# A change to a kernel

A Trainium2 kernel in raw Bass. Each change is traced through the code before it is run; then its result is given, and at the end why.

## The inputs

From the reference program:

~~~python
kernel_name = 'mk_adaln_ffn_d1_seqx_r8_4db4c5'
_drawn_inputs = setup_inputs
def setup_inputs(seed: int=0):
    np.random.seed(seed)
    _w = jnp.asarray
    def _rec_inputs():
        import jax
        import jax.numpy as jnp
        _rk = jax.random.key(seed)
        x = -7.109e-05 + 0.9999 * jax.random.normal(jax.random.fold_in(_rk, 1), (64, 32, 512), jnp.float32)
        _lenS = 32 - jax.random.randint(jax.random.fold_in(_rk, 7), (64,), 0, max(1, 32 // 4) + 1, jnp.int32)
        _lenS2 = 32 - jax.random.randint(jax.random.fold_in(_rk, 8), (64,), 0, max(1, 32 // 4) + 1, jnp.int32)
        itok_B_0_15 = jax.random.randint(jax.random.fold_in(_rk, 11), (64,), 0, 16, jnp.int32)
        return (x, itok_B_0_15)
    x, itok_B_0_15 = _rec_inputs()
    def _L0_cond_setup():
        import jax, jax.numpy as jnp
        import numpy as np
        B, C, T = (64, 32, 512)
        S, D = (16, 32)
        key = jax.random.key(seed)
        k1, k2, k3 = jax.random.split(key, 3)
        x = jax.random.normal(k1, (B, C, T), dtype=jnp.float32)
        condition = jax.random.randint(k2, (B,), 0, S, dtype=jnp.int64)
        bound = float(np.sqrt(6.0 / C))
        weights = jax.random.uniform(k3, (S, C, D), dtype=jnp.float32, minval=-bound, maxval=bound)
        return {'x': x, 'condition': condition, 'weights': weights}
    _L0_cond_all = _L0_cond_setup()
    _L0_cond_in = {k: v for k, v in _L0_cond_all.items() if k in ('weights',)}
    del _L0_cond_all
    def _L0_ffn_setup():
        import jax, jax.numpy as jnp
        import numpy as np
        BATCH, TOK, DIM, OUT = (4, 256, 512, 512)
        E, R, TOP_K = (8, 16, 2)
        SCALING = 16.0 / R
        key = jax.random.key(seed)
        ks = jax.random.split(key, 6)
        return {'x': jax.random.normal(ks[0], (BATCH, TOK, DIM), dtype=jnp.float32), 'W_base': jax.random.normal(ks[1], (OUT, DIM), dtype=jnp.float32) / np.sqrt(DIM), 'b_base': jax.random.normal(ks[2], (OUT,), dtype=jnp.float32) * 0.01, 'W_gate': jax.random.normal(ks[3], (E, DIM), dtype=jnp.float32) * 0.01, 'A': jax.random.normal(ks[4], (E, R, DIM), dtype=jnp.float32) / np.sqrt(DIM), 'B': jax.random.normal(ks[5], (OUT, OUT // OUT * R * 0 + R), dtype=jnp.float32)[None].repeat(E, 0) * 0.0 + jax.random.normal(ks[5], (E, OUT, R), dtype=jnp.float32) * 0.02}
    _L0_ffn_all = _L0_ffn_setup()
    _L0_ffn_in = {k: v for k, v in _L0_ffn_all.items() if k in ('W_base', 'b_base', 'W_gate', 'A', 'B')}
    del _L0_ffn_all
    return {'x': x, 'itok_B_0_15': itok_B_0_15, 'L0_cond_weights': _L0_cond_in['weights'], 'L0_ffn_W_base': _L0_ffn_in['W_base'], 'L0_ffn_b_base': _L0_ffn_in['b_base'], 'L0_ffn_W_gate': _L0_ffn_in['W_gate'], 'L0_ffn_A': _L0_ffn_in['A'], 'L0_ffn_B': _L0_ffn_in['B']}
def setup_inputs(seed=0):
    import zlib
    import numpy as np
    out = dict(_drawn_inputs(seed))
    spreads = {}
    factors = {'L0_ffn_b_base': 8.0}
    for name, (base, spread) in spreads.items():
        noise = np.random.default_rng([zlib.crc32(name.encode()), seed]).standard_normal(out[name].shape)
        drawn = base * np.exp(spread * noise) if base else spread * noise
        out[name] = jnp.asarray(drawn.astype(out[name].dtype))
    for name, factor in factors.items():
        out[name] = (out[name] * factor).astype(out[name].dtype)
    return out
~~~

## The kernel

This version passes the check below.

~~~python
import concourse.bass as bass
from concourse import mybir
from contextlib import ExitStack
def adaln_ffn_kernel(
    nc: bass.Bass,
    x: bass.AP,
    cond: bass.AP,
    cond_w: bass.AP,
    w_all: bass.AP,
    b_lora: bass.AP,
    bias: bass.AP,
    out: bass.AP,
):
    f32 = mybir.dt.float32
    f32r = mybir.dt.float32r
    bf16 = mybir.dt.bfloat16
    i32 = mybir.dt.int32
    u32 = mybir.dt.uint32
    ALU = mybir.AluOpType
    ACT = mybir.ActivationFunctionType
    AXIS = mybir.AxisListType
    P = 128
    BATCHES, C, D = x.shape
    Q = P // C
    TILES = BATCHES // Q
    CHUNKS = D // P
    RANKS = b_lora.shape[0]
    E = w_all.shape[1] - D - RANKS
    R = RANKS // E
    OUT = D
    ROWS = cond_w.shape[0]
    K = ROWS // P
    BASE, H, G = OUT // 2, RANKS // 2, E // 2
    HALF = BASE + H
    ALL = 2 * HALF + E
    SIDE = H + BASE + H + E
    LAST = TILES - 1
    ORDER = [(c, n) for c in range(CHUNKS) for n in range(3)]
    FIRST_ORDER = [(0, 0), (0, 1), (0, 2), (1, 0), (1, 2), (2, 0), (1, 1), (2, 2), (2, 1), (3, 0), (3, 2), (3, 1)]
    SHARED_CHUNK = 1
    STEPS = len(ORDER)
    TURN_AT, LORA_AT = 4, 9
    SECOND_MIX_AT = 4
    TAIL = LAST - 1, LAST
    STEPS_BETWEEN = 8
    TAIL_TURN_AT = 6, 9, 6
    PICKED = 2
    PICK_READY = {(0, 0): 1, (0, K // 2): 2, (1, 0): 3}
    WARM_BEFORE, WARM_BEHIND, WARM_BETWEEN, WARM_AFTER = (512, 512, 512, 256), (512, 512), (128,), ((512,), (128,))
    x_tiles = x.rearrange("(t q) c n -> t (q c) n", q=Q)
    out_tiles = out.rearrange("(t q) c n -> t (q c) n", q=Q)
    batch_cond = cond.rearrange("(q c) t -> c q t", c=C)[0, :, :]
    w_chunks = w_all.rearrange("(c p) n -> c p n", p=P)
    ctx = ExitStack()
    with ctx:
        def sb(name, shape, dt=f32):
            return ctx.enter_context(nc.sbuf_tensor(name, shape, dt))
        def ps(name):
            return ctx.enter_context(nc.psum_tensor(name, [P, 512], f32))
        def sem(name):
            return ctx.enter_context(nc.semaphore(name))
        x_sb = sb("x_sb", [P, TILES, D])
        w_raw = sb("w_raw", [P, CHUNKS, ALL])
        w_hi = sb("w_hi", [P, CHUNKS, ALL], f32r)
        w_lo = sb("w_lo", [P, CHUNKS, ALL], f32r)
        b_raw = sb("b_raw", [P, OUT])
        b_hi = sb("b_hi", [P, OUT], f32r)
        b_lo = sb("b_lo", [P, OUT], f32r)
        bias_sb = sb("bias_sb", [P, OUT])
        ones = nc.const_aps.tensor(1.0, [P, 512], bf16)
        ident = sb("ident", [P, P])
        diag_mask = sb("diag_mask", [P, Q, C])
        channel = sb("channel", [P, 1], i32)
        expert_ids = sb("expert_ids", [P, E])
        first_cond = sb("first_cond", [Q, TILES], i32)
        own_row = sb("own_row", [Q, Q])
        own_cond = sb("own_cond", [Q, PICKED, Q], bf16)
        PARTS = 3
        table = sb("table", [P, PARTS, K, C])
        table_parts = table.ap().bitcast(bf16).rearrange("p s k (d h) -> p s k d h", h=2)[:, :, :, :, 1]
        row_less_channel = sb("row_less_channel", [P, K, C])
        pick = sb("pick", [P, PICKED, K, Q, C], bf16)
        cond_sb = sb("cond_sb", [P, TILES], i32)
        row_ids = sb("row_ids", [P, TILES], i32)
        mixw = sb("mixw", [P, TILES, C])
        mix = [sb(f"mix{i}", [P, Q, C]) for i in range(2)]
        y_hi = [sb(f"y_hi{i}", [P, D], f32r) for i in range(2)]
        y_lo = [sb(f"y_lo{i}", [P, D], f32r) for i in range(2)]
        hw = [sb(f"hw{i}", [P, RANKS]) for i in range(2)]
        hwT_hi = [sb(f"hwT_hi{i}", [P, P], f32r) for i in range(2)]
        hwT_lo = [sb(f"hwT_lo{i}", [P, P], f32r) for i in range(2)]
        top = sb("top", [P, 8])
        top_ids = sb("top_ids", [P, 8], u32)
        one_hot = sb("one_hot", [P, 2, E])
        second = sb("second", [P, 1])
        total = sb("total", [P, 1])
        weight = sb("weight", [P, 1])
        route = sb("route", [P, E])
        y_ps = [ps(f"y_ps{i}") for i in range(2)]
        main_ps = [ctx.enter_context(nc.psum_tensor(f"main_ps{i}", [P, 2, 512], f32)) for i in range(2)]
        hwT_ps = [ps(f"hwT_ps{i}") for i in range(2)]
        cond_ps = main_ps[1][:, 1, 0:PICKED * Q].rearrange("p (t q) -> p t q", t=PICKED)
        picked_ps = [main_ps[t][:, 0, 0:PARTS * C].rearrange("p (s d) -> p s d", s=PARTS) for t in range(PICKED)]
        x_landed = [sem(f"x_landed{t}") for t in range(TILES)]
        mixw_landed = [sem(f"mixw_landed{t}") for t in range(PICKED, TILES)]
        first_cond_landed = sem("first_cond_landed")
        cond_landed = sem("cond_landed")
        table_landed = sem("table_landed")
        w_landed = [sem(f"w_landed{c}") for c in range(CHUNKS)]
        b_landed = sem("b_landed")
        bias_landed = sem("bias_landed")
        own_row_ready = sem("own_row_ready")
        row_less_channel_ready = sem("row_less_channel_ready")
        table_part_ready = sem("table_part_ready")
        channel_ready = sem("channel_ready")
        cleared = sem("cleared")
        mask_cleared = sem("mask_cleared")
        mask_ready = sem("mask_ready")
        experts_ready = sem("experts_ready")
        ident_ready = sem("ident_ready")
        own_cond_ready = sem("own_cond_ready")
        cond_spread = sem("cond_spread")
        pick_ready = sem("pick_ready")
        picked = sem("picked")
        first_mixw_ready = sem("first_mixw_ready")
        rows_ready = sem("rows_ready")
        mix_ready = sem("mix_ready")
        xb_ready = sem("xb_ready")
        w_hi_ready = sem("w_hi_ready")
        w_rest_ready = sem("w_rest_ready")
        w_lo_ready = sem("w_lo_ready")
        b_hi_ready = sem("b_hi_ready")
        b_lo_ready = sem("b_lo_ready")
        first_y_done = sem("first_y_done")
        first_y_hi_ready = sem("first_y_hi_ready")
        first_y_lo_ready = sem("first_y_lo_ready")
        y_done = sem("y_done")
        y_hi_ready = sem("y_hi_ready")
        y_lo_ready = sem("y_lo_ready")
        main_done = sem("main_done")
        top_ready = sem("top_ready")
        ids_ready = sem("ids_ready")
        one_hot_ready = sem("one_hot_ready")
        second_ready = sem("second_ready")
        total_ready = sem("total_ready")
        weight_ready = sem("weight_ready")
        hw_ready = sem("hw_ready")
        hwT_done = sem("hwT_done")
        hwT_hi_ready = sem("hwT_hi_ready")
        hwT_lo_ready = sem("hwT_lo_ready")
        base_done = sem("base_done")
        result_ready = sem("result_ready")
        stored = sem("stored")
        def side_sums(t):
            return main_ps[t % 2][:, 1, 0:SIDE]
        def base_sums(t):
            return [main_ps[t % 2][:, 0, 0:BASE], main_ps[t % 2][:, 1, H:H + BASE]]
        def two_runs(of, step, count):
            first = of[:, 0:count]
            return bass.AP(first.tensor, first.offset, [first.ap[0], [step, 2], [1, count]])
        def first_halves():
            for h, bank in enumerate((y_ps[0], hwT_ps[0])):
                f = slice(h * D // 2, (h + 1) * D // 2)
                yield bank[:, 0:D // 2], y_hi[0][:, f], y_lo[0][:, f]
        block = ctx.enter_context(nc.Block())
        @block.sync
        def _(sp):
            def load_x(t):
                sp.dma_start(x_sb[:, t, :], x_tiles[t, :, :]).then_inc(x_landed[t], 16)
            def load_w(c):
                sp.dma_start(w_raw[:, c, :], w_chunks[c, :, :]).then_inc(w_landed[c], 16)
            sp.dma_start(first_cond[:, :], batch_cond).then_inc(first_cond_landed, 16)
            load_x(0)
            load_w(0)
            load_x(1)
            load_w(1)
            load_w(2)
            load_w(3)
            sp.dma_start(b_raw[:, :], b_lora).then_inc(b_landed, 16)
            load_x(2)
            sp.wait_ge(mixw_landed[0], 16)
            sp.dma_start(bias_sb[:, :], bias.to_broadcast([P, OUT])).then_inc(bias_landed, 16)
            load_x(3)
            for t in range(LAST):
                if t + 4 < TILES:
                    sp.wait_ge(y_done, t + 2)
                    load_x(t + 4)
                sp.wait_ge(result_ready, t + 1)
                sp.dma_start(out_tiles[t, :, :], x_sb[:, t, :]).then_inc(stored, 16)
            sp.wait_ge(result_ready, TILES + 1)
            sp.dma_start(out_tiles[LAST, :, 0:BASE], x_sb[:, LAST, 0:BASE]).then_inc(stored, 16)
            sp.wait_ge(stored, 16 * (TILES + 1))
        @block.gpsimd
        def _(pool):
            pool.memset(own_row[:, :], 0.0).then_inc(cleared, 1)
            pool.wait_ge(cleared, 1)
            pool.affine_select(out=own_row[:, :], in_=own_row[:, :], compare_op=ALU.not_equal,
                               fill=float(C), base=0, pattern=[[-1, Q]], channel_multiplier=1)\
                .then_inc(own_row_ready, 1)
            pool.iota(row_less_channel[:, :, :], [[1, K], [-1, C]], base=0, channel_multiplier=K,
                      allow_small_or_imprecise_dtypes=True).then_inc(row_less_channel_ready, 1)
            pool.wait_ge(own_row_ready, 1)
            pool.wait_ge(row_less_channel_ready, 1)
            for q in range(Q):
                last = pool.iota(channel[q * C:(q + 1) * C, :], [[0, 1]], base=0, channel_multiplier=1)
            last.then_inc(channel_ready, 1)
            pool.wait_ge(channel_ready, 1)
            pool.wait_ge(table_part_ready, 1)
            pool.tensor_tensor(table[:, 2, :, :], table[:, 1, :, :], table_parts[:, 1, :, :],
                               ALU.subtract).then_inc(table_part_ready, 1)
            def gather(t):
                pool.indirect_dma_start(mixw[:, t, :], None, cond_w,
                                        bass.IndirectOffsetOnAxis(row_ids[:, t:t + 1], 0))\
                    .then_inc(mixw_landed[t - PICKED], 16)
            pool.wait_ge(rows_ready, 1)
            gather(2)
            gather(3)
            pool.memset(ident[:, :], 0.0).then_inc(cleared, 1)
            pool.wait_ge(cleared, 2)
            pool.affine_select(out=ident[:, :], in_=ident[:, :], compare_op=ALU.not_equal, fill=1.0,
                               base=0, pattern=[[-1, P]], channel_multiplier=1).then_inc(ident_ready, 1)
            pool.iota(expert_ids[:, :], [[1, E]], base=0, channel_multiplier=0,
                      allow_small_or_imprecise_dtypes=True).then_inc(experts_ready, 1)
            for t in range(4, TILES):
                pool.wait_ge(y_done, t - 2)
                gather(t)
        @block.scalar
        def _(act):
            def split_w(c):
                act.wait_ge(w_landed[c], 16)
                n = slice(0, HALF if c == SHARED_CHUNK else ALL)
                act.activation(w_hi[:, c, n], w_raw[:, c, n], ACT.Copy).then_inc(w_hi_ready, 1)
            def split_y(t):
                act.wait_ge(y_done, t + 1)
                if t >= 2:
                    act.wait_ge(main_done, t - 1)
                act.activation(y_hi[t % 2][:, :], y_ps[t % 2][:, :], ACT.Copy).then_inc(y_hi_ready, 1)
            def exp_second(t):
                act.wait_ge(top_ready, t + 1)
                act.activation(second[:, :], top[:, 0:1], ACT.Exp, bias=top[:, 1:2], scale=-1.0)\
                    .then_inc(second_ready, 1)
            def split_hwT(t):
                act.wait_ge(hwT_done, t + 1)
                if t >= 2:
                    act.wait_ge(base_done, t - 1)
                act.activation(hwT_hi[t % 2][:, :], hwT_ps[t % 2][:, 0:P], ACT.Copy)\
                    .then_inc(hwT_hi_ready, 1)
            act.dma_start(table[:, 0, :, :], cond_w.rearrange("(p k) d -> p k d", k=K)).then_inc(table_landed, 16)
            act.dma_start(cond_sb[:, :], cond).then_inc(cond_landed, 16)
            split_w(0)
            for (y, hi, _), done, ready in zip(first_halves(), (first_y_done, y_done),
                                               (first_y_hi_ready, y_hi_ready)):
                act.wait_ge(done, 1)
                act.activation(hi, y, ACT.Copy).then_inc(ready, 1)
            split_w(1)
            split_w(2)
            split_w(3)
            split_y(1)
            act.wait_ge(b_landed, 16)
            act.activation(b_hi[:, :], b_raw[:, :], ACT.Copy).then_inc(b_hi_ready, 1)
            for t in range(1, TILES):
                exp_second(t - 1)
                if t < LAST:
                    split_y(t + 1)
                split_hwT(t - 1)
            exp_second(LAST)
            split_hwT(LAST)
            act.wait_ge(result_ready, TILES)
            act.dma_start(out_tiles[LAST, :, BASE:OUT], x_sb[:, LAST, BASE:OUT]).then_inc(stored, 16)
        @block.vector
        def _(dve):
            dve.memset(diag_mask[:, :, :], 0.0).then_inc(mask_cleared, 1)
            dve.wait_ge(mask_cleared, 1)
            for q in range(Q):
                last = dve.memset(diag_mask[q * C:(q + 1) * C, q, :], 1.0)
            last.then_inc(mask_ready, 1)
            dve.wait_ge(first_cond_landed, 16)
            dve.wait_ge(own_row_ready, 1)
            dve.tensor_tensor(own_cond[:, :, :], own_row[:, :].unsqueeze(1).to_broadcast([Q, PICKED, Q]),
                              first_cond[:, 0:PICKED].unsqueeze(2).to_broadcast([Q, PICKED, Q]),
                              ALU.mult).then_inc(own_cond_ready, 1)
            dve.wait_ge(table_landed, 16)
            dve.tensor_tensor(table[:, 1, :, :], table[:, 0, :, :], table_parts[:, 0, :, :],
                              ALU.subtract).then_inc(table_part_ready, 1)
            dve.wait_ge(row_less_channel_ready, 1)
            dve.wait_ge(cond_spread, 1)
            def compare(t, rows):
                shape = [P, rows.stop - rows.start, Q, C]
                dve.tensor_tensor(pick[:, t, rows, :, :],
                                  cond_ps[:, t, :].unsqueeze(1).unsqueeze(3).to_broadcast(shape),
                                  row_less_channel[:, rows, :].unsqueeze(2).to_broadcast(shape),
                                  ALU.is_equal).then_inc(pick_ready, 1)
            compare(0, slice(0, K // 2))
            compare(0, slice(K // 2, K))
            compare(1, slice(0, K))
            def select(t):
                if t < PICKED:
                    dve.wait_ge(picked, t + 1)
                    dve.tensor_reduce(mixw[:, t, :], picked_ps[t].rearrange("p s d -> p d s"), AXIS.X, ALU.add)\
                        .then_inc(first_mixw_ready, 1)
                    dve.wait_ge(first_mixw_ready, t + 1)
                    dve.wait_ge(mask_ready, 1)
                else:
                    dve.wait_ge(mixw_landed[t - PICKED], 16)
                if t >= 2:
                    dve.wait_ge(y_done, t - 1)
                dve.tensor_tensor(mix[t % 2][:, :, :],
                                  mixw[:, t, :].unsqueeze(1).to_broadcast([P, Q, C]),
                                  diag_mask[:, :, :], ALU.mult).then_inc(mix_ready, 1)
            def low_w(c):
                dve.wait_ge(w_hi_ready, c + 1)
                dve.tensor_tensor(w_lo[:, c, :], w_raw[:, c, :], w_hi[:, c, :].bitcast(f32),
                                  ALU.subtract).then_inc(w_lo_ready, 1)
            def high_w_rest():
                dve.wait_ge(w_landed[SHARED_CHUNK], 16)
                dve.tensor_copy(w_hi[:, SHARED_CHUNK, HALF:ALL], w_raw[:, SHARED_CHUNK, HALF:ALL])\
                    .then_inc(w_rest_ready, 1)
                dve.wait_ge(w_rest_ready, 1)
            def low_b():
                dve.wait_ge(b_hi_ready, 1)
                dve.tensor_tensor(b_lo[:, :], b_raw[:, :], b_hi[:, :].bitcast(f32), ALU.subtract)\
                    .then_inc(b_lo_ready, 1)
            def low_y(t):
                dve.wait_ge(y_hi_ready, t + 1)
                dve.tensor_tensor(y_lo[t % 2][:, :], y_ps[t % 2][:, :], y_hi[t % 2][:, :].bitcast(f32),
                                  ALU.subtract).then_inc(y_lo_ready, 1)
            def route_tile(t, h, logits):
                dve.wait_ge(main_done, t + 1)
                if t >= 1:
                    dve.wait_ge(second_ready, t)
                dve.max(top[:, :], logits).then_inc(top_ready, 1)
                dve.wait_ge(top_ready, t + 1)
                dve.max_index(top_ids[:, :], top[:, :], logits).then_inc(ids_ready, 1)
                dve.wait_ge(ids_ready, t + 1)
                dve.tensor_tensor(one_hot[:, :, :],
                                  expert_ids[:, :].unsqueeze(1).to_broadcast([P, 2, E]),
                                  top_ids[:, 0:2].unsqueeze(2).to_broadcast([P, 2, E]),
                                  ALU.is_equal).then_inc(one_hot_ready, 1)
                dve.wait_ge(second_ready, t + 1)
                dve.tensor_scalar(total[:, :], second[:, :], 1.0, None, ALU.add).then_inc(total_ready, 1)
                dve.wait_ge(one_hot_ready, t + 1)
                if t >= 1:
                    dve.wait_ge(hw_ready, t)
                dve.scalar_tensor_tensor(out=route[:, :], in0=one_hot[:, 1, :], scalar=second[:, 0:1],
                                         in1=one_hot[:, 0, :], op0=ALU.mult, op1=ALU.add)
                dve.wait_ge(total_ready, t + 1)
                dve.reciprocal(weight[:, :], total[:, :]).then_inc(weight_ready, 1)
                dve.wait_ge(weight_ready, t + 1)
                dve.scalar_tensor_tensor(
                    out=hw[t % 2][:, :].rearrange("p (h e r) -> p h e r", h=2, e=G),
                    in0=h.rearrange("p h (e r) -> p h e r", e=G),
                    scalar=weight[:, 0:1],
                    in1=route[:, :].rearrange("p (h e) -> p h e", h=2).unsqueeze(3).to_broadcast([P, 2, G, R]),
                    op0=ALU.mult, op1=ALU.mult).then_inc(hw_ready, 1)
            def low_hwT(t):
                dve.wait_ge(hwT_hi_ready, t + 1)
                dve.tensor_tensor(hwT_lo[t % 2][:, :], hwT_ps[t % 2][:, 0:P], hwT_hi[t % 2][:, :].bitcast(f32),
                                  ALU.subtract).then_inc(hwT_lo_ready, 1)
            def add_bias(t):
                if t == 0:
                    dve.wait_ge(bias_landed, 16)
                dve.wait_ge(y_done, t + 1)
                dve.tensor_tensor(x_sb[:, t, :], x_sb[:, t, :], bias_sb[:, :], ALU.add).then_inc(xb_ready, 1)
            def finish(t, sums):
                tile = x_sb[:, t, :].rearrange("p (h n) -> p h n", h=2)
                dve.tensor_tensor(tile, sums, tile, ALU.add).then_inc(result_ready, 1)
            select(0)
            dve.wait_ge(cond_landed, 16)
            dve.wait_ge(channel_ready, 1)
            dve.scalar_tensor_tensor(out=row_ids[:, :], in0=cond_sb[:, :], scalar=float(C),
                                     in1=channel[:, 0:1].to_broadcast([P, TILES]),
                                     op0=ALU.mult, op1=ALU.add).then_inc(rows_ready, 1)
            select(1)
            low_w(0)
            for (y, hi, lo), have, ready in zip(first_halves(), (first_y_hi_ready, y_hi_ready),
                                                (first_y_lo_ready, y_lo_ready)):
                dve.wait_ge(have, 1)
                dve.tensor_tensor(lo, y, hi.bitcast(f32), ALU.subtract).then_inc(ready, 1)
            high_w_rest()
            low_w(1)
            low_w(2)
            low_w(3)
            low_y(1)
            select(2)
            dve.wait_ge(experts_ready, 1)
            def route_tail(t):
                side = side_sums(t)
                route_tile(t, two_runs(side, H + BASE, H), side[:, SIDE - E:SIDE])
            for t in range(1, LAST):
                before = main_ps[(t - 1) % 2]
                route_tile(t - 1, before[:, :, BASE:HALF], before[:, 1, HALF:HALF + E])
                if t == 1:
                    low_b()
                if t + 2 < TILES:
                    select(t + 2)
                if t < LAST - 1:
                    low_hwT(t - 1)
                    low_y(t + 1)
                else:
                    low_y(t + 1)
                    low_hwT(t - 1)
                if t < LAST - 2:
                    add_bias(t - 1)
                if t == LAST - 3:
                    add_bias(LAST - 3)
                if t == LAST - 2:
                    add_bias(LAST - 2)
                    add_bias(LAST - 1)
                if t == LAST - 1:
                    add_bias(LAST)
                dve.wait_ge(base_done, t)
                dve.wait_ge(xb_ready, t)
                finish(t - 1, before[:, :, 0:BASE])
            route_tail(LAST - 1)
            low_hwT(LAST - 1)
            route_tail(LAST)
            dve.wait_ge(base_done, LAST)
            dve.wait_ge(xb_ready, TILES)
            finish(LAST - 1, two_runs(main_ps[(LAST - 1) % 2].ap().rearrange("p h n -> p (h n)"), 512 + H, BASE))
            low_hwT(LAST)
            for i, half in enumerate((1, 0)):
                n = slice(half * BASE, (half + 1) * BASE)
                dve.wait_ge(base_done, LAST + i + 1)
                dve.tensor_tensor(x_sb[:, LAST, n], base_sums(LAST)[half], x_sb[:, LAST, n],
                                  ALU.add).then_inc(result_ready, 1)
        @block.tensor
        def _(pe):
            def warm_up(columns):
                for n in columns:
                    pe.matmul(hwT_ps[1][:, 0:n], ones[:, 0:P], ones[:, 0:n], start=True, stop=True)
            def mix_tile(t):
                pe.wait_ge(mix_ready, t + 1)
                pe.wait_ge(x_landed[t], 16)
                if t >= 2:
                    pe.wait_ge(y_lo_ready, t - 1)
                for c in range(CHUNKS):
                    f = slice(c * P, (c + 1) * P)
                    dst = y_ps[t % 2][:, f]
                    if t == 0 and c >= CHUNKS // 2:
                        dst = hwT_ps[0][:, (c - CHUNKS // 2) * P:(c - CHUNKS // 2 + 1) * P]
                    last = pe.matmul(dst, x_sb[:, t, f], mix[t % 2][:, :, :], start=True, stop=True)
                    if t == 0 and c == CHUNKS // 2 - 1:
                        last.then_inc(first_y_done, 1)
                last.then_inc(y_done, 1)
            def operands(c, n, t):
                y, w = ((y_hi, w_hi), (y_hi, w_lo), (y_lo, w_hi))[n]
                return y[t % 2][:, c * P:(c + 1) * P], w[:, c, :]
            def main_step(t, i, c, n):
                y, w = operands(c, n, t)
                for half in range(2):
                    n_cols = HALF + half * E
                    last = pe.matmul(main_ps[t % 2][:, half, 0:n_cols], y,
                                     w[:, half * HALF:half * HALF + n_cols],
                                     start=i == 0, stop=i == STEPS - 1)
                if i == STEPS - 1:
                    last.then_inc(main_done, 1)
            def turn(t):
                pe.wait_ge(hw_ready, t + 1)
                if t >= 2:
                    pe.wait_ge(hwT_lo_ready, t - 1)
                pe.transpose(hwT_ps[t % 2][:, 0:P], hw[t % 2][:, :], ident[:, :]).then_inc(hwT_done, 1)
            def lora(t, sums):
                pe.wait_ge(hwT_lo_ready, t + 1)
                for n, (h, w) in enumerate(((hwT_hi, b_hi), (hwT_hi, b_lo), (hwT_lo, b_hi))):
                    for half in range(2):
                        last = pe.matmul(sums[half], h[t % 2][:, :],
                                         w[:, half * BASE:(half + 1) * BASE],
                                         start=False, stop=n == 2, skip_group_check=True)
                last.then_inc(base_done, 1)
            warm_up(WARM_BEFORE)
            pe.wait_ge(own_cond_ready, 1)
            pe.matmul(cond_ps, ones[0:Q, 0:P], own_cond[:, :, :], start=True, stop=True).then_inc(cond_spread, 1)
            warm_up(WARM_BEHIND)
            pe.wait_ge(table_part_ready, PARTS - 1)
            for t in range(PICKED):
                for k in range(K):
                    if (t, k) in PICK_READY:
                        pe.wait_ge(pick_ready, PICK_READY[t, k])
                    last = pe.matmul(picked_ps[t], pick[:, t, k, :, :], table_parts[:, :, k, :],
                                     start=k == 0, stop=k == K - 1)
                    if (t, k) == (0, K // 2 - 1):
                        warm_up(WARM_BETWEEN)
                last.then_inc(picked, 1)
                warm_up(WARM_AFTER[t])
            mix_tile(0)
            mix_tile(1)
            for i, (c, n) in enumerate(FIRST_ORDER):
                if n == 0:
                    pe.wait_ge(w_hi_ready, c + 1)
                    if c == SHARED_CHUNK:
                        pe.wait_ge(w_rest_ready, 1)
                if n == 1:
                    pe.wait_ge(w_lo_ready, c + 1)
                if i == 0:
                    pe.wait_ge(first_y_hi_ready, 1)
                if (c, n) == (0, 2):
                    pe.wait_ge(first_y_lo_ready, 1)
                if (c, n) == (CHUNKS // 2, 0):
                    pe.wait_ge(y_lo_ready, 1)
                main_step(0, i, c, n)
            pe.wait_ge(ident_ready, 1)
            for t in range(1, LAST - 1):
                if t > 1:
                    mix_tile(t + 1)
                if t == 1:
                    pe.wait_ge(y_hi_ready, 2)
                else:
                    pe.wait_ge(y_lo_ready, t + 1)
                    pe.wait_ge(result_ready, t - 1)
                for i, (c, n) in enumerate(ORDER):
                    if t == 1 and (c, n) == (0, 2):
                        pe.wait_ge(y_lo_ready, 2)
                    if i == SECOND_MIX_AT and t == 1:
                        mix_tile(2)
                    if i == TURN_AT:
                        turn(t - 1)
                    if i == LORA_AT:
                        if t == 1:
                            pe.wait_ge(b_lo_ready, 1)
                        lora(t - 1, [main_ps[(t - 1) % 2][:, half, 0:BASE] for half in range(2)])
                    main_step(t, i, c, n)
            def side_step(t, i):
                y, w = operands(*ORDER[i], t)
                last = pe.matmul(side_sums(t), y, w[:, BASE:ALL], start=i == 0, stop=i == STEPS - 1)
                if i == STEPS - 1:
                    last.then_inc(main_done, 1)
            def base_step(t, i):
                y, w = operands(*ORDER[i], t)
                pe.matmul(base_sums(t)[0], y, w[:, 0:BASE], start=i == 0, stop=i == STEPS - 1)
            one, two = TAIL
            mix_tile(two)
            pe.wait_ge(y_lo_ready, one + 1)
            pe.wait_ge(result_ready, one - 1)
            for i in range(STEPS):
                if i == TAIL_TURN_AT[0]:
                    turn(one - 1)
                side_step(one, i)
            lora(one - 1, [main_ps[(one - 1) % 2][:, half, 0:BASE] for half in range(2)])
            for i in range(STEPS_BETWEEN):
                base_step(one, i)
            pe.wait_ge(y_lo_ready, two + 1)
            pe.wait_ge(result_ready, two - 1)
            for i in range(STEPS):
                if i == TAIL_TURN_AT[1]:
                    turn(one)
                side_step(two, i)
            for i in range(STEPS_BETWEEN, STEPS):
                base_step(one, i)
            lora(one, base_sums(one))
            for i in range(STEPS):
                if i == TAIL_TURN_AT[2]:
                    turn(two)
                base_step(two, i)
            pe.wait_ge(hwT_hi_ready, TILES)
            for half in (1, 0):
                n = slice(half * BASE, (half + 1) * BASE)
                for k, (h, w) in enumerate(((hwT_hi, b_hi), (hwT_hi, b_lo), (hwT_lo, b_hi))):
                    if half == 1 and k == 2:
                        pe.wait_ge(hwT_lo_ready, TILES)
                    last = pe.matmul(base_sums(two)[half], h[two % 2][:, :], w[:, n], start=False, stop=k == 2,
                                     skip_group_check=True)
                last.then_inc(base_done, 1)
def kernel(**inputs):
    import numpy as np
    import concourse.bacc as bacc
    from concourse import mybir as mb
    from concourse.bass_utils import run_bass_kernel_spmd as run
    batches, channels, features = inputs["x"].shape
    quarter = 128 // channels
    ranks = inputs["L0_ffn_A"].shape[0] * inputs["L0_ffn_A"].shape[1]
    half_out, half_e = features // 2, inputs["L0_ffn_A"].shape[0] // 2
    base, gate = np.asarray(inputs["L0_ffn_W_base"]), np.asarray(inputs["L0_ffn_W_gate"])
    down, up = np.asarray(inputs["L0_ffn_A"]), np.asarray(inputs["L0_ffn_B"])
    columns = []
    for h in range(2):
        experts = slice(h * half_e, (h + 1) * half_e)
        columns += [base[h * half_out:(h + 1) * half_out], down[experts].reshape(-1, features)]
    arrays = {
        "x": inputs["x"],
        "cond": np.repeat(np.asarray(inputs["itok_B_0_15"]).reshape(-1, quarter).T, channels, axis=0),
        "cond_w": inputs["L0_cond_weights"].reshape(-1, channels),
        "w_all": np.concatenate(columns + [gate], axis=0).T,
        "b_lora": up.transpose(0, 2, 1).reshape(ranks, -1),
        "bias": inputs["L0_ffn_b_base"].reshape(1, -1),
    }
    arrays = {name: np.ascontiguousarray(a) for name, a in arrays.items()}
    nc = bacc.Bacc("TRN2", target_bir_lowering=False, num_devices=1)
    args = [nc.dram_tensor(name, a.shape, mb.dt.from_np(a.dtype), kind="ExternalInput").ap()
            for name, a in arrays.items()]
    out = nc.dram_tensor("out", (batches, channels, features), mb.dt.float32, kind="ExternalOutput").ap()
    adaln_ffn_kernel(nc, *args, out)
    r = run(nc, [arrays], core_ids=[0])
    return r.results[0]["out"]
~~~

## The check

Each version is built for the chip and then run in the instruction-level simulator with its race detector on. The run must end, and the outputs must be finite and agree with the reference within bounds. A version can fail by a data race, a semaphore race, a deadlock, NaN or inf, wrong values, a read of memory that it has not written, or a refusal by the build. The simulator fills memory that was never written with NaN and refuses most reads of bytes that still belong to an earlier tile. The race detector takes semaphore waits and drains, with what follows from them, as order. Queue order serves between TensorE's matmuls and transposes, except in the row-tile case below; on another engine it does not order a compute instruction's write after an earlier compute instruction's read, whatever the distance. It also counts as data races, when nothing orders them, two engines on one PSUM bank and 32-partition quadrant, reads included; two matmuls from different row tiles of one tiling mode into one bank and quadrant; and two Pool instructions in which different Q7 cores both read or both write the same 16 partitions, the cores being counted from each operand's start partition. A wait on an engine's compute instruction covers its earlier compute instructions. Most reads of SBUF or PSUM bytes last written under another tensor's name are refused, padding included.

## Change 1, to the kernel above

~~~diff
--- before.py
+++ after.py
@@ -150,6 +150,8 @@
         hwT_lo_ready = sem("hwT_lo_ready")
         base_done = sem("base_done")
         result_ready = sem("result_ready")
+        base_begun = sem("base_begun")
+        quarter_ready = sem("quarter_ready")
         stored = sem("stored")
         def side_sums(t):
             return main_ps[t % 2][:, 1, 0:SIDE]
@@ -187,9 +189,11 @@
                     load_x(t + 4)
                 sp.wait_ge(result_ready, t + 1)
                 sp.dma_start(out_tiles[t, :, :], x_sb[:, t, :]).then_inc(stored, 16)
+            sp.wait_ge(result_ready, TILES)
+            sp.dma_start(out_tiles[LAST, :, BASE:OUT], x_sb[:, LAST, BASE:OUT]).then_inc(stored, 16)
             sp.wait_ge(result_ready, TILES + 1)
-            sp.dma_start(out_tiles[LAST, :, 0:BASE], x_sb[:, LAST, 0:BASE]).then_inc(stored, 16)
-            sp.wait_ge(stored, 16 * (TILES + 1))
+            sp.dma_start(out_tiles[LAST, :, BASE // 2:BASE], x_sb[:, LAST, BASE // 2:BASE]).then_inc(stored, 16)
+            sp.wait_ge(stored, 16 * (TILES + 2))
         @block.gpsimd
         def _(pool):
             pool.memset(own_row[:, :], 0.0).then_inc(cleared, 1)
@@ -265,8 +269,11 @@
                 split_hwT(t - 1)
             exp_second(LAST)
             split_hwT(LAST)
-            act.wait_ge(result_ready, TILES)
-            act.dma_start(out_tiles[LAST, :, BASE:OUT], x_sb[:, LAST, BASE:OUT]).then_inc(stored, 16)
+            act.wait_ge(base_done, LAST + 2)
+            act.activation(x_sb[:, LAST, 0:BASE // 2], base_sums(LAST)[0][:, 0:BASE // 2], ACT.Copy)\
+                .then_inc(quarter_ready, 1)
+            act.wait_ge(quarter_ready, 1)
+            act.dma_start(out_tiles[LAST, :, 0:BASE // 2], x_sb[:, LAST, 0:BASE // 2]).then_inc(stored, 16)
         @block.vector
         def _(dve):
             dve.memset(diag_mask[:, :, :], 0.0).then_inc(mask_cleared, 1)
@@ -407,22 +414,27 @@
                     add_bias(LAST - 2)
                     add_bias(LAST - 1)
                 if t == LAST - 1:
-                    add_bias(LAST)
+                    dve.tensor_tensor(x_sb[:, LAST, BASE:OUT], x_sb[:, LAST, BASE:OUT], bias_sb[:, BASE:OUT],
+                                      ALU.add).then_inc(xb_ready, 1)
                 dve.wait_ge(base_done, t)
                 dve.wait_ge(xb_ready, t)
                 finish(t - 1, before[:, :, 0:BASE])
             route_tail(LAST - 1)
             low_hwT(LAST - 1)
+            dve.wait_ge(result_ready, LAST - 1)
+            dve.tensor_tensor(base_sums(LAST)[0], x_sb[:, LAST, 0:BASE], bias_sb[:, 0:BASE],
+                              ALU.add).then_inc(base_begun, 1)
             route_tail(LAST)
             dve.wait_ge(base_done, LAST)
             dve.wait_ge(xb_ready, TILES)
             finish(LAST - 1, two_runs(main_ps[(LAST - 1) % 2].ap().rearrange("p h n -> p (h n)"), 512 + H, BASE))
             low_hwT(LAST)
-            for i, half in enumerate((1, 0)):
-                n = slice(half * BASE, (half + 1) * BASE)
-                dve.wait_ge(base_done, LAST + i + 1)
-                dve.tensor_tensor(x_sb[:, LAST, n], base_sums(LAST)[half], x_sb[:, LAST, n],
-                                  ALU.add).then_inc(result_ready, 1)
+            dve.wait_ge(base_done, LAST + 1)
+            dve.tensor_tensor(x_sb[:, LAST, BASE:OUT], base_sums(LAST)[1], x_sb[:, LAST, BASE:OUT],
+                              ALU.add).then_inc(result_ready, 1)
+            dve.wait_ge(base_done, LAST + 2)
+            dve.tensor_copy(x_sb[:, LAST, BASE // 2:BASE], base_sums(LAST)[0][:, BASE // 2:BASE])\
+                .then_inc(result_ready, 1)
         @block.tensor
         def _(pe):
             def warm_up(columns):
@@ -526,7 +538,8 @@
                     last.then_inc(main_done, 1)
             def base_step(t, i):
                 y, w = operands(*ORDER[i], t)
-                pe.matmul(base_sums(t)[0], y, w[:, 0:BASE], start=i == 0, stop=i == STEPS - 1)
+                pe.matmul(base_sums(t)[0], y, w[:, 0:BASE], start=i == 0 and t != LAST, stop=i == STEPS - 1,
+                          skip_group_check=t == LAST)
             one, two = TAIL
             mix_tile(two)
             pe.wait_ge(y_lo_ready, one + 1)
@@ -547,6 +560,7 @@
             for i in range(STEPS_BETWEEN, STEPS):
                 base_step(one, i)
             lora(one, base_sums(one))
+            pe.wait_ge(base_begun, 1)
             for i in range(STEPS):
                 if i == TAIL_TURN_AT[2]:
                     turn(two)
~~~

### Trace

1. The hunks, in order.
- New semaphores `base_begun`, `quarter_ready`.
- SP: stores tile LAST columns BASE:OUT after `result_ready >= TILES`, columns BASE//2:BASE after `TILES + 1`; final wait on `stored` becomes 16·(TILES+2).
- ACT: its store of BASE:OUT is replaced by a copy of `base_sums(LAST)[0][:, 0:BASE//2]` into `x_sb`, after `base_done >= LAST + 2`, then a store of those columns.
- DVE loop: `add_bias(LAST)` becomes an add on columns BASE:OUT only, without `add_bias`'s waits.
- DVE tail: x + bias for columns 0:BASE is written into `base_sums(LAST)[0]` (PSUM), incrementing `base_begun`; the last loop becomes an add for half 1 and a `tensor_copy` of `base_sums(LAST)[0][:, BASE//2:BASE]`.
- PE: `base_step` has no `start` for t = LAST; `pe.wait_ge(base_begun, 1)` precedes those steps.

2. Numbers. x is (64, 32, 512): C = 32, Q = 4, TILES = 16, LAST = 15, D = OUT = 512, BASE = 256. RANKS = 8·16 = 128, H = 64, HALF = 320, E = 8, SIDE = 392. `main_ps[i]` is [128, 2, 512] fp32, so index 0 of the middle dimension is one 2 KiB bank and index 1 the next. LAST % 2 = 1, so `base_sums(15)[0]` is `main_ps[1][:, 0, 0:256]`, called bank A here, and `side_sums(15)` and `base_sums(15)[1]` are in `main_ps[1][:, 1, :]`, bank B.

3. Counts. `result_ready`: `finish(t - 1)` for t = 1..14 gives 14, `finish(14)` gives 15, the half-1 add 16, the `tensor_copy` 17. SP waits for 16 before BASE:OUT and 17 before 128:256, which match their producers. All increments come from DVE. `stored`: 15 tiles in the SP loop, two more SP stores, one ACT store: 18 DMAs, 288 = 16·18, and only the full total is waited for. `base_done`: `lora` for tiles 0..12 in the loop t = 1..13 gives 13, `lora(13)` 14, `lora(14)` 15, half 1 gives 16, half 0 gives 17. LAST + 1 = 16 and LAST + 2 = 17 are both reachable. The three stores cover columns 0:128, 128:256 and 256:512 once each.

4. The partial bias add at t = 14 lost `dve.wait_ge(y_done, 16)`. Is the write to `x_sb[:, 15, 256:512]` still after `mix_tile(15)` reads it? In the same trip `low_y(15)` comes earlier and waits `y_hi_ready >= 16`. That increment is `split_y(15)`, which follows `act.wait_ge(y_done, 16)`. The chain also carries `x_landed[15]`, waited in `mix_tile(15)`. `bias_landed` was waited at `add_bias(0)`. `xb_ready`: t = 1..12 give 12, t = 12 adds one, t = 13 adds two, t = 14 one: 16, which meets `dve.wait_ge(xb_ready, TILES)` before the half-1 add reads those columns.

5. The seed write into bank A. Who used bank A last? Tile 13: `main_step(13, ...)`, `lora(13)` (`base_done` 14), the DVE reads `route_tile(13)` and `finish(13)`. `dve.wait_ge(base_done, 14)` precedes `finish(13)`, and the new `dve.wait_ge(result_ready, 14)` covers `finish(13)` and the earlier DVE reads. Does TensorE write bank A while the seed lands? `side_step(15, i)` writes bank B, `base_step(14, i)` and `lora(14)` write `main_ps[0]`, `turn` writes `hwT_ps`. The next write to bank A is `base_step(15, 0)`, behind `pe.wait_ge(base_begun, 1)`. The output is fp32 in PSUM with two SBUF inputs from partition 0, which VectorE allows. The inputs `x_sb[:, 15, 0:256]` and `bias_sb` were DMA-written, ordered as in step 4.

6. Could `base_begun` close a cycle? The seed follows `route_tail(14)` (needs `main_done` 15, from `side_step(14, 11)`) and `low_hwT(14)` (needs `turn(14)`, issued at step 9 of `side_step(15)`). Both are before the PE wait in PE's program. After the seed, `route_tail(15)` needs `main_done` 16 from `side_step(15, 11)`, also before it. No cycle forms.

7. Does the group without `start` add onto the seed? The Trainium skill, PSUM — Partial Sum Buffer, states that VectorE writes leave the written-bits alone, and that a matmul without the first flag adds where the bit is set and overwrites where it is clear. The last `start=True` in bank A is `main_step(13, 0)` on `main_ps[1][:, 0, 0:320]`, over all 128 partitions, which sets bits on columns 0:320. `side_step(15, 0)` has `start=True` but clears bank B only. Columns 0:256 keep their bits, so `base_step(15, 0..11)` and the half-0 LoRA matmuls accumulate onto x + bias. The sum equals what the old add produced, up to fp32 ordering. `skip_group_check=t == LAST` is set on these matmuls. The values are sound.

8. The two final readers of bank A. ACT: `act.wait_ge(base_done, LAST + 2)`, then `act.activation(x_sb[:, LAST, 0:BASE // 2], base_sums(LAST)[0][:, 0:BASE // 2], ACT.Copy)`, a read of bank A columns 0:128 on partitions 0..127. DVE: `dve.wait_ge(base_done, LAST + 2)`, then `dve.tensor_copy(x_sb[:, LAST, BASE // 2:BASE], base_sums(LAST)[0][:, BASE // 2:BASE])`, a read of bank A columns 128:256 on partitions 0..127. Both are released by the same increment, `base_done` reaching 17. Does anything order one against the other? The last waits ACT makes before its copy are `top_ready` 16, `hwT_done` 16, `base_done` 14 and 17; none is incremented by the DVE copy, whose only signal is `result_ready` 17, waited by SP alone. The waits DVE makes before its copy end with `hwT_hi_ready` 16, `base_done` 16 and 17; `hwT_hi_ready` 16 is `split_hwT(15)`, which is before the ACT copy, and `quarter_ready` is waited by ACT only. Columns 0:128 and 128:256 span bytes 0..1023 of the same 2 KiB bank, in all four quadrants. The same skill page states that a ScalarE read and a VectorE read on one bank and quadrant collide even at disjoint columns, and the check counts that pair as a data race, reads included. The two reads are unordered on every schedule.

9. Remaining places. ACT's write of `x_sb[:, 15, 0:128]` follows the seed's read of it through `base_begun`, then PE, then `base_done` 17. DVE's write of columns 128:256 follows the same read through the same chain. ACT's store waits `quarter_ready >= 1` on its own copy. The DVE half-1 add reads bank B after `base_done` 16, while TensorE's remaining half-0 matmuls write bank A, a different bank. The ACT copy reads bank A while that add reads bank B, also apart. Two more semaphores are added, and no SBUF or PSUM is added.

10. Weighing. The counts, the seed and the written-bits hold, and no deadlock or unwritten read appears. One fault stands: the ScalarE copy and the VectorE copy read `main_ps[1][:, 0, :]` with no wait between them, which does not depend on the schedule. The forecast is a data race, reported as a PSUM bank conflict at the end of tile 15.

Verdict before the run: it fails with a data race (chance of passing: 4 in 100).

### Result

The version failed with a data race.

~~~text
PsumBankConflict: PSUM bank conflict (core 0): Activation READ(main_ps1) and the earlier DVE READ(main_ps1) both use PSUM bank 4, partitions 0-31, and nothing orders them: the earlier instruction is DVE instruction #214 and engine Activation is only synchronized with DVE instructions through #212.
Prior Instruction I-834 : DVE TensorCopy wait:S[base_done]>=17 out=[dt.float32@x_sb_set+7808:[[8192, 128], [1, 128]]] in=[dt.float32@main_ps1_set+128:[[1024, 128], [1, 128]]]  update:S[result_ready]++1
Current Instruction I-342 : ACT Activation wait:S[base_done]>=17 out=[dt.float32@x_sb_set+7680:[[8192, 128], [1, 128]]] in=[dt.float32@main_ps1_set:[[1024, 128], [1, 128]], 0, 1, 0] func=ActivationFunctionType.Copy  update:S[quarter_ready]++1
~~~

## Trying a fix

Step 8 found this fault. The message pairs its two readers: DVE `TensorCopy` I-834 at `main_ps1` offset 128 and Activation I-342 at offset 0, both on bank 4, partitions 0-31, both released by `base_done` 17. A split by partition quadrants keeps the two copies unordered.

~~~diff
--- before.py
+++ after.py
@@ -193,5 +193,5 @@
             sp.dma_start(out_tiles[LAST, :, BASE:OUT], x_sb[:, LAST, BASE:OUT]).then_inc(stored, 16)
             sp.wait_ge(result_ready, TILES + 1)
-            sp.dma_start(out_tiles[LAST, :, BASE // 2:BASE], x_sb[:, LAST, BASE // 2:BASE]).then_inc(stored, 16)
+            sp.dma_start(out_tiles[LAST, P // 2:P, 0:BASE], x_sb[P // 2:P, LAST, 0:BASE]).then_inc(stored, 16)
             sp.wait_ge(stored, 16 * (TILES + 2))
         @block.gpsimd
@@ -271,8 +271,8 @@
             split_hwT(LAST)
             act.wait_ge(base_done, LAST + 2)
-            act.activation(x_sb[:, LAST, 0:BASE // 2], base_sums(LAST)[0][:, 0:BASE // 2], ACT.Copy)\
+            act.activation(x_sb[0:P // 2, LAST, 0:BASE], base_sums(LAST)[0][0:P // 2, :], ACT.Copy)\
                 .then_inc(quarter_ready, 1)
             act.wait_ge(quarter_ready, 1)
-            act.dma_start(out_tiles[LAST, :, 0:BASE // 2], x_sb[:, LAST, 0:BASE // 2]).then_inc(stored, 16)
+            act.dma_start(out_tiles[LAST, 0:P // 2, 0:BASE], x_sb[0:P // 2, LAST, 0:BASE]).then_inc(stored, 16)
         @block.vector
         def _(dve):
@@ -434,5 +434,5 @@
                               ALU.add).then_inc(result_ready, 1)
             dve.wait_ge(base_done, LAST + 2)
-            dve.tensor_copy(x_sb[:, LAST, BASE // 2:BASE], base_sums(LAST)[0][:, BASE // 2:BASE])\
+            dve.tensor_copy(x_sb[P // 2:P, LAST, 0:BASE], base_sums(LAST)[0][P // 2:P, :])\
                 .then_inc(result_ready, 1)
         @block.tensor
~~~

ACT now reads bank A on partitions 0..63 and DVE on 64..127, so they share no quadrant. Each store covers the rows its own engine copied, and the two join to all 128 partitions of columns 0:256. The counts of `stored`, `result_ready` and `quarter_ready` stay as they are. The remaining risks are a hidden fault in the seeded accumulation and the form of the partition slices; both look small, so a pass is likely. Chance of passing: 91 in 100.

The patched version passed the check.

The run confirms that the quadrant split cures the fault and that the seeded group in bank A gives values within bounds; the patched version was not run on a chip. No order is added, and both engines still copy half of the result each. What changes is the shape: 64 partitions of 256 columns instead of 128 partitions of 128 columns. The printed code shows no other place to mend. The three hunks were run only together.

## Why change 1 failed

The deciding rule is in the check and in the Trainium skill, PSUM — Partial Sum Buffer: two engines may not use one bank and 32-partition quadrant at once, reads and disjoint columns included. Before the change VectorE alone read half 0 of `base_sums(LAST)`, so no second reader could meet that read in bank A.

By the same page a chip is harmed when the reads overlap: status 1004, and mostly wrong data for the readers (not run).

The trace in hindsight. Step 8 decided it. Steps 3 and 5, on the counts and on the seed write, hold as well.

Step 7 names `skip_group_check`, whose definition is not printed; its argument rests on the written-bits. The patched version keeps the seed write and the group without `start`, so the simulator accepts that accumulation; on a chip it is not run.

To carry over. When the evacuation of a PSUM result is split between ScalarE and VectorE, compute the bank and quadrant of each piece. Disjoint columns of one bank can still collide where the pieces share a quadrant and nothing orders the two engines, so the pieces need different banks or quadrants, or a wait between them.
